# A change to a kernel

A Trainium2 kernel in raw Bass. Each change is traced through the code before it is run; then its result is given, and at the end why.

## The inputs

From the reference program:

~~~python
kernel_name = 'mk_seq_postln_d1_jaxref_r8_b1ae79'
_drawn_inputs = setup_inputs
def setup_inputs(seed: int=0):
    np.random.seed(seed)
    _w = jnp.asarray
    def _L0_attn_setup():
        import jax, jax.numpy as jnp
        import numpy as np
        D_MODEL = 256
        N_HEAD = 16
        HEAD_DIM = D_MODEL // N_HEAD
        SCALE = 1.0 / HEAD_DIM ** 0.5
        key = jax.random.key(seed)
        kx, kq, kk, kv, ko = jax.random.split(key, 5)
        std = 1.0 / np.sqrt(D_MODEL)
        return {'x': jax.random.normal(kx, (2, 256, D_MODEL), dtype=jnp.float32), 'w_q': jax.random.normal(kq, (D_MODEL, D_MODEL), dtype=jnp.float32) * std, 'w_k': jax.random.normal(kk, (D_MODEL, D_MODEL), dtype=jnp.float32) * std, 'w_v': jax.random.normal(kv, (D_MODEL, D_MODEL), dtype=jnp.float32) * std, 'w_o': jax.random.normal(ko, (D_MODEL, D_MODEL), dtype=jnp.float32) * std}
    _L0_attn_in = _L0_attn_setup()
    def _L0_ffn_setup():
        import math
        import jax, jax.numpy as jnp
        import numpy as np
        NUM_EXPERTS = 8
        TOP_K = 2
        CAP_FACTOR = 1.25
        D_MODEL = 256
        D_HIDDEN = 1024
        B, S = (4, 256)
        key = jax.random.key(seed)
        ks = jax.random.split(key, 6)
        x = jax.random.normal(ks[0], (B, S, D_MODEL), dtype=jnp.float32)
        gating_w = jax.random.normal(ks[1], (D_MODEL, NUM_EXPERTS), dtype=jnp.float32) * (1.0 / math.sqrt(D_MODEL))
        w1 = jax.random.normal(ks[2], (NUM_EXPERTS, D_MODEL, D_HIDDEN), dtype=jnp.float32) * (1.0 / math.sqrt(D_MODEL))
        b1 = jnp.zeros((NUM_EXPERTS, D_HIDDEN), dtype=jnp.float32)
        w2 = jax.random.normal(ks[3], (NUM_EXPERTS, D_HIDDEN, D_MODEL), dtype=jnp.float32) * (1.0 / math.sqrt(D_HIDDEN))
        b2 = jnp.zeros((NUM_EXPERTS, D_MODEL), dtype=jnp.float32)
        return {'x': x, 'gating_w': gating_w, 'w1': w1, 'b1': b1, 'w2': w2, 'b2': b2}
    _L0_ffn_in = _L0_ffn_setup()
    _d = {'L0_attn_x': _L0_attn_in['x'], 'L0_attn_w_q': _L0_attn_in['w_q'], 'L0_attn_w_k': _L0_attn_in['w_k'], 'L0_attn_w_v': _L0_attn_in['w_v'], 'L0_attn_w_o': _L0_attn_in['w_o'], 'L0_ffn_gating_w': _L0_ffn_in['gating_w'], 'L0_ffn_w1': _L0_ffn_in['w1'], 'L0_ffn_b1': _L0_ffn_in['b1'], 'L0_ffn_w2': _L0_ffn_in['w2'], 'L0_ffn_b2': _L0_ffn_in['b2']}
    _x0 = _d['L0_attn_x']
    _d['L0_attn_x'] = jax.random.normal(jax.random.fold_in(jax.random.key(seed), 1), (16, 256, 256), dtype=_x0.dtype)
    del _x0
    return _d
def setup_inputs(seed=0):
    import zlib
    import numpy as np
    out = dict(_drawn_inputs(seed))
    spreads = {'L0_ffn_b1': (0.0, 0.1), 'L0_ffn_b2': (0.0, 0.1)}
    factors = {}
    for name, (base, spread) in spreads.items():
        noise = np.random.default_rng([zlib.crc32(name.encode()), seed]).standard_normal(out[name].shape)
        drawn = base * np.exp(spread * noise) if base else spread * noise
        out[name] = jnp.asarray(drawn.astype(out[name].dtype))
    for name, factor in factors.items():
        out[name] = (out[name] * factor).astype(out[name].dtype)
    return out
~~~

## The kernel

This version passes the check below. Parts that the changes do not touch are left out, as marked.

~~~python
from contextlib import ExitStack
import concourse.bass as bass
from concourse import mybir
F32 = mybir.dt.float32
F32R = mybir.dt.float32r
BF16 = mybir.dt.bfloat16
I32 = mybir.dt.int32
U32 = mybir.dt.uint32
ALU = mybir.AluOpType
ACT = mybir.ActivationFunctionType
# ... lines 11 to 16 stand in the diff
    for semaphore, value in waits:
        engine.wait_ge(semaphore, value)
    engine.sem_inc(passed, 1)
def build(nc, x_d, wq_d, wk_d, wv_d, wo_d, gw_d, w1_d, b1_d, w2_d, b2_d, out_d):
    NB, S, D = x_d.shape
    T = NB * S
    R = 16
    H = D // R
    NE, _, FF = w1_d.shape
    TOPK = 2
    CAP = -(-(T * TOPK * 5) // (NE * 4))
    SCALE = R ** -0.5
    QC = S // P
    DK = D // P
    HH = P // R
    FT = FF // P
    BLK = CAP // P
    NC = BLK // QC
    C = QC * P
    TRASH = BLK * P
    x1_d = nc.dram_tensor("x1_rows", (T + TRASH, D), F32, kind="Internal").ap()
    acc_d = nc.dram_tensor("acc_rows", (T + TRASH, D), F32, kind="Internal").ap()
    list_d = nc.dram_tensor("slot_list", (NE * CAP, 2), I32, kind="Internal").ap()
# ... lines 40 to 42 left out
    list_v = list_d.rearrange("(e p j) w -> p e (j w)", e=NE, p=P)
    top = ExitStack()
    def sem(name, ctx=top):
        return ctx.enter_context(nc.semaphore(name))
    def sb(name, shape, dt=F32, ctx=top):
        return ctx.enter_context(nc.sbuf_tensor(name, shape, dt))
    with top:
        wide = [top.enter_context(nc.psum_tensor(f"wide{i}", [P, 2, 512], F32)) for i in range(2)]
        single = [top.enter_context(nc.psum_tensor(f"bank{i}", [P, 512], F32)) for i in range(4)]
        banks = [w[:, i, :] for w in wide for i in range(2)] + [s[:, :] for s in single]
        ident = sb("ident", [P, P])
        b1T = sb("b1T", [P, NE * FT])
        w1_raw = sb("w1_raw", [P, DK, FF])
# ... lines 56 to 61 stand in the diff
def due(turn, offset, count):
    n, rest = divmod(turn - offset, 8)
    return n if rest == 0 and 0 <= n < count else None
def pair_of(turn, offset, count):
    n, u = divmod(turn - offset, 8)
    return (n, u) if 0 <= n < count else None
def attention(nc, g):
# ... lines 69 to 75 stand in the diff
    QUADS = H // 4
    PAIRS = H // 2
    XB, SB, VB = 7, 3, 3
    HALF = P // 2
    KEYS = 3 * R
    ctx = ExitStack()
    with ctx:
        def sem(name):
            return ctx.enter_context(nc.semaphore(name))
        def sb(name, shape, dt=F32):
            return ctx.enter_context(nc.sbuf_tensor(name, shape, dt))
# ... lines 87 to 97 left out
        zrow = sb("zrow", [P, D])
        ones_f = sb("ones_f", [2, PAIRS, S])
        tok = sb("tok", [P, QC])
        x_sb = [sb(f"x_sb{i}", [P, QC, D]) for i in range(XB)]
        xT_f = sb("xT_f", [P, DK, S])
        xT_hi = [sb(f"xT_hi{i}", [P, DK, S], F32R) for i in range(2)]
# ... lines 104 to 110 stand in the diff
        mT_lo = sb("mT_lo", [H, S], F32R)
        probs = sb("probs", [P, 4, 2, QC, S])
        u_sb = sb("u_sb", [P, QUADS, S])
        rec = sb("rec", [P, QC, H])
        attn = sb("attn", [P, QC, D])
        aT_hi = sb("aT_hi", [P, DK, S], F32R)
# ... lines 117 to 136 left out
        ex = [sb(f"ex{i}", [P, QC, NE]) for i in range(2)]
        over = sb("over", [P, QC, NE])
        slot = [sb(f"slot{i}", [P, QC, NE]) for i in range(2)]
# ... lines 140 to 146 left out
        p2 = sb("p2", [P, QC, TOPK, 2])
        dest_f = sb("dest_f", [P, QC, TOPK])
        inv = sb("inv", [P, QC])
        minus_one = sb("minus_one", [P, QC])
        zsum_t, den_t, den2_t, inv_t = (sb(n, [P, QC]) for n in ("zsum_t", "den_t", "den2_t", "inv_t"))
        pick_t = sb("pick_t", [P, QC, TOPK, NE])
# ... lines 153 to 160 stand in the diff
        wT_ready, wT_hi_done, wT_lo_done = sem("wT_ready"), sem("wT_hi_done"), sem("wT_lo_done")
        b1_loaded, gate_loaded, b1T_ready, b1T_done, gate_done = (
# ... lines 163 to 169 left out
        stacked = [sem(f"stacked{i}") for i in range(SB)]
        s_ready, max_done = sem("s_ready"), sem("max_done")
        mT_ready, mT_hi_done, mT_lo_done, shift_in = sem("mT_ready"), sem("mT_hi_done"), sem("mT_lo_done"), sem("shift_in")
        st_ready, exp_done = sem("st_ready"), sem("exp_done")
# ... lines 174 to 186 left out
        inv_done, last_done = sem("inv_done"), sem("last_done")
        place_done = sem("place_done")
# ... lines 189 to 201 stand in the diff
        def bank(i, **kw):
            return banks[i].rearrange("p (a b) -> p a b", **kw)
        def from_bank(w, c):
            t = banks[WB[w]][:, c * D:c * D + D]
# ... lines 206 to 211 stand in the diff
            def load_x(n):
                sp.dma_start(x_sb[n % XB][:, :, :], x_v[n]).then_inc(x_loaded[n % XB], 16)
# ... lines 214 to 221 left out
            for st in stack:
                for x in range(2):
                    row = HALF * x + KEYS
                    sp.dma_start(st[row:row + 2, :, 1, :].bitcast(F32), ones_f[:, :, :]).then_inc(keys_ready, 16)
            for turn in range(LAST + 1):
# ... lines 227 to 232 left out
                if n is not None:
                    sp.wait_ge(mT_hi_done, n + 1)
                    sp.wait_ge(mT_lo_done, n + 1)
                    for x in range(2):
                        row = HALF * x + KEYS
                        for i, src in enumerate((mT_hi, mT_lo)):
                            sp.dma_start(stack[n % SB][row + i:row + i + 1, :, 0, :].bitcast(F32),
                                         src[PAIRS * x:PAIRS * (x + 1), :].bitcast(F32)).then_inc(shift_in, 16)
# ... lines 241 to 246 left out
                if n is not None:
                    sp.wait_ge(q_lo_done, n + 1)
                    if n >= SB:
                        sp.wait_ge(st_ready, PAIRS * (n - SB + 1))
                    sp.wait_ge(k_lo_done, n + 1)
                    for x in range(2):
                        rows = slice(HALF * x, HALF * (x + 1))
# ... lines 254 to 256 left out
                        dst = [stack[n % SB][HALF * x + t:HALF * x + KEYS:3].bitcast(F32) for t in range(3)]
                        pair = [d.rearrange("r u w t -> r u (w t)") for d in dst]
                        sp.dma_start(dst[0].rearrange("r u w t -> r (u w) t"), hi_hi[n % 2][rows].bitcast(F32)).then_inc(stacked[n % SB], 16)
                        sp.dma_start(pair[1], q_lo_k_hi).then_inc(stacked[n % SB], 16)
                        sp.dma_start(pair[2], q_hi_k_lo).then_inc(stacked[n % SB], 16)
# ... lines 262 to 276 stand in the diff
            pool.wait_ge(ident0, 1)
            nc.gpsimd.affine_select(out=ident[:, :], in_=ident[:, :], compare_op=ALU.not_equal, fill=1.0,
# ... lines 279 to 286 left out
            nc.gpsimd.iota(fill[:, :, :, 0], pattern=[[0, NE], [P, BLK]], base=T, channel_multiplier=1).then_inc(zeros_ready, 1)
# ... lines 288 to 291 left out
            nc.gpsimd.memset(expo[:, :], -0.5).then_inc(consts_ready, 1)
            nc.gpsimd.memset(minus_one[:, :], -1.0).then_inc(consts_ready, 1)
# ... lines 294 to 300 stand in the diff
                pool.wait_ge(slot_done, m + 1)
                pool.wait_ge(destf_done, m)
                for c in range(QC):
                    ins = nc.gpsimd.tensor_tensor(pick[:, c], hot[m % 2][:, c], s[:, c, :].unsqueeze(1).to_broadcast([P, TOPK, NE]), ALU.mult)
                ins.then_inc(pick_done, 1)
                pool.wait_ge(z4_done, m + 1)
                nc.gpsimd.tensor_tensor(z2[:, :, :], z4[:, :, 0:2], z4[:, :, 2:4], ALU.add).then_inc(z2_done, 1)
                pool.wait_ge(pick_done, m + 1)
                nc.gpsimd.tensor_tensor(p4[:, :, :, :], pick[:, :, :, 0:4], pick[:, :, :, 4:8], ALU.add).then_inc(p4_done, 1)
                pool.wait_ge(z2_done, m + 1)
                nc.gpsimd.tensor_tensor(zsum[:, :], z2[:, :, 0], z2[:, :, 1], ALU.add).then_inc(zsum_done, 1)
                pool.wait_ge(p4_done, m + 1)
                nc.gpsimd.tensor_tensor(p2[:, :, :, :], p4[:, :, :, 0:2], p4[:, :, :, 2:4], ALU.add).then_inc(p2_done, 1)
                pool.wait_ge(zsum_done, m + 1)
                pool.wait_ge(den2_done, m)
                nc.gpsimd.tensor_scalar(den[:, :], zsum[:, :], 1e-8, 1.0, ALU.mult, ALU.add).then_inc(den_done, 1)
                pool.wait_ge(ixf_done, m + 1)
                pool.wait_ge(dest_done, m)
                nc.gpsimd.tensor_scalar(base_f[:, :, :], ixf[m % 2][:, :, :], float(CAP), None, ALU.mult).then_inc(base_done, 1)
                pool.wait_ge(p2_done, m + 1)
                nc.gpsimd.tensor_tensor(dest_f[:, :, :], p2[:, :, :, 0], p2[:, :, :, 1], ALU.add).then_inc(destf_done, 1)
# ... lines 322 to 336 stand in the diff
                nc.gpsimd.tensor_tensor(it[:, :, :, 1].bitcast(F32), e[:, :, 0:TOPK], inv[:, :].unsqueeze(2).to_broadcast([P, QC, TOPK]),
                                        ALU.mult).then_inc(weight_done, 1)
                pool.wait_ge(token_done, m + 1)
# ... lines 340 to 354 stand in the diff
                    pool.wait_ge(mv_done, m + 1)
                    pool.wait_ge(x1_done, m)
                    nc.gpsimd.tensor_scalar(veps[:, :], mv[:, :, 1], EPS, None, ALU.add).then_inc(veps_done, 1)
# ... lines 358 to 370 left out
                if n is not None:
                    pool.wait_ge(xT_hi_done, n + 1)
                    nc.gpsimd.tensor_tensor(xT_lo[n % 2][:, :, :], xT_f[:, :, :], xT_hi[n % 2][:, :, :].bitcast(F32),
                                            ALU.subtract).then_inc(xT_lo_done, 1)
# ... lines 375 to 379 left out
                m = due(turn, X1T + 1, TAIL)
                if m is not None:
# ... lines 382 to 394 stand in the diff
                act.wait_ge(xT_ready, n + 1)
                act.wait_ge(xT_lo_done, n)
                nc.scalar.activation(xT_f[:, :, :], bank(BC, a=DK), ACT.Copy).then_inc(xT_copied, 1)
            for w in range(4):
                act.wait_ge(wT_ready, w + 1)
                for c in range(DK):
# ... lines 401 to 405 left out
            nc.scalar.activation(b1T[:, :], banks[0][:, 0:NE * FT], ACT.Copy).then_inc(b1T_done, 1)
            act.wait_ge(gate_loaded, 16)
            nc.scalar.activation(gate_hi[:, :, :, :], gate_raw[:, :, :].unsqueeze(2).to_broadcast([P, DK, GW // NE, NE]),
                                 ACT.Copy).then_inc(gate_done, 1)
            def qk_hi(n, w, ready, done):
                act.wait_ge(ready, n + 1)
                if n >= 2:
                    act.wait_ge(stacked[(n - 2) % SB], 96 * ((n - 2) // SB + 1))
                nc.scalar.activation(qk[n % 2][:, :, QK_HI[w], :], bank(BC, a=G), ACT.Copy).then_inc(done, 1)
            def u_copy(n, half):
                act.wait_ge(pv_ready, QUADS * n + 2 * half + 2)
                act.wait_ge(uT_ready, n)
                nc.scalar.activation(u_sb[:, 2 * half:2 * half + 2, :], bank(BU, a=2), ACT.Copy).then_inc(u_done, 1)
            for turn in range(LAST + 1):
                p = pair_of(turn, ST0, NB)
                if p is not None:
                    i = PAIRS * p[0] + p[1]
# ... lines 423 to 431 stand in the diff
                        act.wait_ge(weight_done, m - 1)
                    nc.scalar.activation(ex[m % 2][:, :, :], dmx[:, :, :], ACT.Exp).then_inc(ex_done, 1)
# ... lines 434 to 444 left out
                if n is not None:
# ... lines 446 to 448 left out
                    nc.scalar.activation(mT_hi[:, :], banks[BB][0:H, 0:S], ACT.Copy).then_inc(mT_hi_done, 1)
# ... lines 450 to 460 left out
                if m is not None:
                    act.wait_ge(aT_ready, m + 1)
                    act.wait_ge(o_ready, m)
                    nc.scalar.activation(aT_hi[:, :, :], bank(BA, a=DK), ACT.Copy).then_inc(aT_hi_done, 1)
                m = due(turn, X1T, NB)
                if m is not None:
                    act.wait_ge(x1T_ready, m + 1)
                    act.wait_ge(x1T_lo_done, m)
                    if m < TAIL:
                        nc.scalar.activation(x1T_f[:, :, :], bank(BB, a=DK), ACT.Copy).then_inc(x1T_copied, 1)
                    else:
                        act.wait_ge(lg_ready, m)
                        nc.scalar.activation(x1T_hi[:, :, :], bank(BB, a=DK), ACT.Copy).then_inc(x1T_hi_done, 1)
# ... lines 474 to 483 left out
                if n is not None:
                    qk_hi(n, 0, q_ready, q_hi_done)
# ... lines 486 to 491 stand in the diff
            for w in range(4):
                dve.wait_ge(wT_hi_done, w + 1)
                for c in range(DK):
                    ins = nc.vector.tensor_tensor(by_feature(wT_lo, w, c), from_bank(w, c),
                                                  by_feature(wT_hi, w, c).bitcast(F32), ALU.subtract)
                ins.then_inc(wT_lo_done, 1)
            dve.wait_ge(gate_done, 1)
            nc.vector.tensor_tensor(gate_lo[:, :, :, :], gate_raw[:, :, :].unsqueeze(2).to_broadcast([P, DK, GW // NE, NE]),
                                    gate_hi[:, :, :, :].bitcast(F32), ALU.subtract).then_inc(gate_done, 1)
# ... lines 501 to 503 left out
            def qk_lo(n, w, hi_done, lo_done):
                dve.wait_ge(hi_done, n + 1)
                nc.vector.tensor_tensor(qk[n % 2][:, :, QK_LO[w], :], bank(BC, a=G),
                                        qk[n % 2][:, :, QK_HI[w], :].bitcast(F32), ALU.subtract).then_inc(lo_done, 1)
# ... lines 508 to 533 left out
            def chosen(m):
                dve.wait_ge(mx_done, m + 1)
                dve.wait_ge(ex_done, m)
                nc.vector.tensor_tensor(dmx[:, :, :], mx[:, :, :], mx[:, :, 0:1].to_broadcast([P, QC, NE]),
# ... lines 538 to 548 stand in the diff
                ins.then_inc(hot_done, 1)
                dve.wait_ge(hot_done, m + 1)
                dve.wait_ge(pos_ready, m)
                dve.wait_ge(seen_done, m)
                nc.vector.tensor_tensor(mask[:, :, :], hot[m % 2][:, :, 0, :], hot[m % 2][:, :, 1, :], ALU.add).then_inc(mask_done, 1)
                dve.wait_ge(mask_done, m + 1)
                nc.vector.tensor_tensor(seen_t[:, :], seen[m % 2][:, :], mask[:, 0, :], ALU.add).then_inc(seen_mid, 1)
                dve.wait_ge(seen_mid, m + 1)
                nc.vector.tensor_tensor(seen[1 - m % 2][:, :], seen_t[:, :], mask[:, 1, :], ALU.add).then_inc(seen_done, 1)
            def slots(m):
                pos = banks[BC][:, 0:QC * NE].rearrange("p (c e) -> p c e", c=QC)
                dve.wait_ge(pos_ready, m + 1)
                dve.wait_ge(slot_done, m)
# ... lines 562 to 571 stand in the diff
                for c in range(QC):
# ... lines 573 to 579 stand in the diff
                nc.vector.tensor_reduce(dest_t[:, :, :], pick_t[:, :, :, :], X, ALU.add).then_inc(last_done, 1)
# ... lines 581 to 588 stand in the diff
                nc.vector.reciprocal(inv_t[:, :], den2_t[:, :]).then_inc(last_done, 1)
                dve.wait_ge(last_done, step + 8)
                nc.vector.tensor_tensor(it[:, :, :, 1].bitcast(F32), e[:, :, 0:TOPK], inv_t[:, :].unsqueeze(2).to_broadcast([P, QC, TOPK]),
                                        ALU.mult).then_inc(weight_done, 1)
                dve.wait_ge(token_done, m + 1)
                nc.vector.tensor_scalar(tok[:, :], tok[:, :], float(S), None, ALU.add).then_inc(tok_done, 1)
            for turn in range(LAST + 1):
                p = pair_of(turn, S0, NB)
                if p is not None:
                    n, u = p
                    dve.wait_ge(s_ready, PAIRS * n + u + 1)
# ... lines 600 to 612 stand in the diff
                    qk_lo(n, 0, q_hi_done, q_lo_done)
# ... lines 614 to 619 stand in the diff
                m = due(turn, LN, NB)
# ... lines 621 to 628 left out
                    ins.then_inc(mv_done, 1)
# ... lines 630 to 640 stand in the diff
                    nc.vector.tensor_tensor(aT_lo[:, :, :], bank(BA, a=DK), aT_hi[:, :, :].bitcast(F32),
                                            ALU.subtract).then_inc(aT_lo_done, 1)
                m = due(turn, O + 1, NB)
                if m is not None:
# ... lines 645 to 647 left out
                    nc.vector.tensor_tensor(y[:, :, :], bank(BA, a=QC), x_sb[m % XB][:, :, :], ALU.add).then_inc(y_done, 1)
                m = due(turn, X1T, NB)
                if m is not None and m >= TAIL:
                    dve.wait_ge(x1T_hi_done, m + 1)
                    nc.vector.tensor_tensor(x1T_lo[:, :, :], bank(BB, a=DK), x1T_hi[:, :, :].bitcast(F32),
                                            ALU.subtract).then_inc(x1T_lo_done, 1)
# ... lines 654 to 659 stand in the diff
            for w in range(4):
                pe.wait_ge(w_loaded[w], 16)
                for c in range(DK):
                    for r in range(QC):
                        ins = nc.tensor.transpose(banks[WB[w]][:, c * D + r * P:c * D + r * P + P],
# ... lines 665 to 674 left out
            nc.tensor.transpose(banks[0][:, 0:NE * FT], b1_raw[:, :], ident[0:NE * FT, 0:NE * FT]).then_inc(b1T_ready, 1)
# ... lines 676 to 693 left out
            def by_row_tile(bk, src_hi, src_lo, w, c):
                return product(banks[bk][:, c * D:c * D + D], split_pairs(
                    lambda i: src_hi[:, i, c * P:c * P + P], lambda i: src_lo[:, i, c * P:c * P + P],
                    lambda i: wT_hi[:, w, i, :], lambda i: wT_lo[:, w, i, :]))
            def scores(n, u):
                st, i = stack[n % SB], PAIRS * n + u
                if i == 0:
# ... lines 701 to 725 stand in the diff
                pe.wait_ge(exp_done, PAIRS * n + 2 * t + 2)
# ... lines 727 to 739 left out
            for turn in range(LAST + 1):
# ... lines 741 to 747 left out
                if n is not None:
                    pe.wait_ge(max_done, PAIRS * (n + 1))
# ... lines 750 to 850 left out
def experts(nc, g):
    x1_d, acc_d, list_v, w1_d, w2_d, b2_d = g["x1_d"], g["acc_d"], g["list_v"], g["w1_d"], g["w2_d"], g["b2_d"]
    NE, FT, D, DK, FF, C, BLK, NC, QC = g["NE"], g["FT"], g["D"], g["DK"], g["FF"], g["C"], g["BLK"], g["NC"], g["QC"]
# ... lines 854 to 860 stand in the diff
        def sem(name):
# ... lines 862 to 872 stand in the diff
        h_hi = [sb(f"h_hi{i}", [P, FT, C], F32R) for i in range(3)]
# ... lines 874 to 883 stand in the diff
        added = [sem(f"added{c}") for c in range(NC)]
        BZ, BO, BT = (0, 1, 2, 3), (4, 5), (6, 7)
        def bank(i, **kw):
            return banks[i].rearrange("p (a b) -> p a b", **kw)
# ... lines 888 to 896 stand in the diff
                sp.wait_ge(w2_hi_done, PARTS * e)
                sp.wait_ge(w2_lo_done, PARTS * e)
                sp.dma_start(w2_raw[:, :, :], w2_d[e].rearrange("(f p) d -> p f d", p=P)).then_inc(w2_loaded, 16)
            for c in range(NC):
                sp.wait_ge(added[c], 16 * QC * NE)
        @block.gpsimd
        def _(pool):
            pool.wait_ge(lists_loaded, 16)
            def gather(e, c):
                n = NC * e + c
                if n >= NC:
                    pool.wait_ge(gT_ready, n - NC + 1)
                for r in range(QC):
                    nc.gpsimd.indirect_dma_start(
                        out=rows[c][:, r, :], out_offset=None, in_=x1_d,
                        in_offset=bass.IndirectOffsetOnAxis(ap=lists[:, e, QC * c + r, 0:1], axis=0)).then_inc(gathered[c], 16)
            def add_back(e, c):
                pool.wait_ge(ow_done, QC * (NC * e + c + 1))
                if c == 0 and e > 0:
                    for i in range(NC):
                        pool.wait_ge(added[i], 16 * QC * e)
                for r in range(QC):
# ... lines 919 to 925 stand in the diff
                    gather((n + AHEAD) // NC, (n + AHEAD) % NC)
                add_back(n // NC, n % NC)
        @block.scalar
        def _(act):
            def split_w1(e):
                act.wait_ge(w1_loaded, 16 * (e + 1))
                act.wait_ge(z_ready, PAIRS * NC * e)
                for i in range(PARTS):
                    f = slice(i * (FF // PARTS), (i + 1) * (FF // PARTS))
                    nc.scalar.activation(w1_hi[:, :, f], w1_raw[:, :, f], ACT.Copy).then_inc(w1_hi_done, 1)
            def split_w2(e):
                act.wait_ge(w2_loaded, 16 * (e + 1))
                act.wait_ge(eo_ready, NC * e)
                for i in range(PARTS):
                    f = slice(i * (FT // PARTS), (i + 1) * (FT // PARTS))
                    nc.scalar.activation(w2_hi[:, f, :], w2_raw[:, f, :], ACT.Copy).then_inc(w2_hi_done, 1)
            def rows_hi(e, c):
                n = NC * e + c
                act.wait_ge(gT_ready, n + 1)
                if not (isinstance(n, int) and n < 3):
                    act.wait_ge(z_ready, PAIRS * (n - 1))
                nc.scalar.activation(g_hi[HBUF[c]][:, :, :], bank(BT[c % 2], a=DK), ACT.Copy).then_inc(g_hi_done, 1)
# ... lines 948 to 967 left out
        def _(dve):
            def split_w1(e):
# ... lines 970 to 974 left out
            def split_w2(e):
# ... lines 976 to 1007 left out
        def _(pe):
# ... lines 1009 to 1018 left out
            def layer1(e, c):
                n = NC * e + c
                pe.wait_ge(g_lo_done, n + 1)
                G_hi, G_lo = g_hi[HBUF[c]], g_lo[HBUF[c]]
                for m in range(PAIRS):
                    if c == 0 and m % (PAIRS // PARTS) == 0:
                        pe.wait_ge(w1_lo_done, PARTS * e + m // (PAIRS // PARTS) + 1)
                    if not (isinstance(n, int) and n == 0):
                        pe.wait_ge(h_done, PAIRS * (n - 1) + m + 1)
                    for i in range(2):
                        f = slice((2 * m + i) * P, (2 * m + i + 1) * P)
                        out = bank(BZ[m], a=2)[:, i, :]
                        for k in range(DK):
                            nc.tensor.matmul(out, w1_hi[:, k, f], G_hi[:, k, :], start=(k == 0), stop=False)
                            nc.tensor.matmul(out, w1_hi[:, k, f], G_lo[:, k, :], start=False, stop=False)
                            ins = nc.tensor.matmul(out, w1_lo[:, k, f], G_hi[:, k, :], start=False, stop=(k == DK - 1))
                    ins.then_inc(z_ready, 1)
            def layer2(e, c):
# ... lines 1037 to 1040 left out
                for r in range(QC):
                    rs = slice(r * P, r * P + P)
                    out = bank(BO[c % 2], a=QC)[:, r, :]
                    for f in range(FT):
                        if r == 0 and c == 0 and f % (FT // PARTS) == 0:
                            pe.wait_ge(w2_lo_done, PARTS * e + f // (FT // PARTS) + 1)
                        if r == 0 and f % 2 == 0:
                            pe.wait_ge(h_lo_done, PAIRS * n + f // 2 + 1)
# ... lines 1049 to 1053 left out
def expert_order(engine, NE, NC, take_in, layer1, layer2, split_w1, split_w2):
    def split(fn, e):
        if fn:
            fn(e)
    def body(e, last):
        for c in range(NC):
# ... lines 1060 to 1063 left out
            if c + 1 < NC:
                layer1(e, c + 1)
            elif not last:
                layer1(e + 1, 0)
            if c + 1 == NC - 1 and not last:
                split(split_w1, e + 1)
# ... lines 1070 to 1080 stand in the diff
    acc_d, out_d, T, D = g["acc_d"], g["out_d"], g["T"], g["D"]
    GROUP = 4
# ... lines 1083 to 1087 left out
        def sem(name):
            return ctx.enter_context(nc.semaphore(name))
        def sb(name, shape, dt=F32):
            return ctx.enter_context(nc.sbuf_tensor(name, shape, dt))
# ... lines 1092 to 1161 left out
~~~

## The check

Each version is built for the chip and then run in the instruction-level simulator with its race detector on. The run must end, and the outputs must be finite and agree with the reference within bounds. A version can fail by a data race, a semaphore race, a deadlock, NaN or inf, wrong values, a read of memory that it has not written, or a refusal by the build. The simulator fills memory that was never written with NaN and refuses most reads of bytes that still belong to an earlier tile.

## Change 1, to the kernel above

~~~diff
--- before.py
+++ after.py
@@ -11,6 +11,7 @@
 X = mybir.AxisListType.X
 P = 128
 EPS = 1e-5
+PARTS = 2
 GW = 128
 HBUF = (0, 1, 0, 1, 2)
 def wait_apart(engine, passed, *waits):
@@ -56,6 +57,15 @@
         w2_raw = sb("w2_raw", [P, FT, D])
         expo = sb("expo", [P, QC])
         w1_loaded, w2_loaded, b2_loaded = sem("w1_loaded"), sem("w2_loaded"), sem("b2_loaded")
+        w1_hi_done, w1_lo_done, w2_hi_done, w2_lo_done = sem("w1_hi_done"), sem("w1_lo_done"), sem("w2_hi_done"), sem("w2_lo_done")
+        list0_loaded, lists_loaded = sem("list0_loaded"), sem("lists_loaded")
+        gathered = [sem(f"gathered{c}") for c in range(NC)]
+        stack = [sb(f"stack{i}", [P, H // 2, 2, S], F32R) for i in range(3)]
+        space = [t[:, :, :, :].rearrange("p u w t -> p (u w t)") for t in stack]
+        w1_hi, w1_lo = (space[1][:, i * DK * FF:(i + 1) * DK * FF].rearrange("p (k f) -> p k f", k=DK) for i in range(2))
+        w2_hi, w2_lo = (space[2][:, i * FT * D:(i + 1) * FT * D].rearrange("p (f d) -> p f d", f=FT) for i in range(2))
+        rows = [space[0][:, c * QC * D:(c + 1) * QC * D].bitcast(F32).rearrange("p (r d) -> p r d", r=QC) for c in range(NC)]
+        lists = space[0][:, NC * QC * D:NC * QC * D + NE * BLK * 2].bitcast(I32).rearrange("p (e j w) -> p e j w", e=NE, w=2)
         attention(nc, locals())
         experts(nc, locals())
         last_norm(nc, locals())
@@ -69,7 +79,7 @@
     (x_v, x1_v, acc_v, list_v, x1_d, acc_d, list_d) = (
         g["x_v"], g["x1_v"], g["acc_v"], g["list_v"], g["x1_d"], g["acc_d"], g["list_d"])
     NB, S, D, T, R, H = g["NB"], g["S"], g["D"], g["T"], g["R"], g["H"]
-    QC, DK, HH, NE, FT, CAP, BLK = g["QC"], g["DK"], g["HH"], g["NE"], g["FT"], g["CAP"], g["BLK"]
+    QC, DK, HH, NE, FT, FF, CAP, BLK = g["QC"], g["DK"], g["HH"], g["NE"], g["FT"], g["FF"], g["CAP"], g["BLK"]
     SCALE, TRASH, TOPK = g["SCALE"], g["TRASH"], g["TOPK"]
     banks, wide, ident, b1T, expo = g["banks"], g["wide"], g["ident"], g["b1T"], g["expo"]
     G = H // HH
@@ -104,7 +114,7 @@
         xT_lo = [sb(f"xT_lo{i}", [P, DK, S], F32R) for i in range(2)]
         qk = [sb(f"qk{i}", [P, G, 6, S], F32R) for i in range(2)]
         hi_hi = [t[:, :, :, :].rearrange("p g a t -> p (g a t)").rearrange("p (j z t) -> p j z t", z=3, t=S)[:, :, 0, :] for t in qk]
-        stack = [sb(f"stack{i}", [P, PAIRS, 2, S], F32R) for i in range(SB)]
+        stack, lists = g["stack"], g["lists"]
         v_aug = [sb(f"v_aug{i}", [P, QC, H, 32]) for i in range(VB)]
         negm = [sb(f"negm{i}", [P, QC, 2, PAIRS]) for i in range(2)]
         mT_hi = sb("mT_hi", [H, S], F32R)
@@ -153,8 +163,8 @@
         base_t, dest_t = (sb(n, [P, QC, TOPK]) for n in ("base_t", "dest_t"))
         place = sb("place", [P, QC, TOPK])
         base_f = sb("base_f", [P, QC, TOPK])
-        dest = [sb(f"dest{i}", [P, QC, TOPK], I32) for i in range(2)]
-        item = [sb(f"item{i}", [P, QC, TOPK, 2], I32) for i in range(2)]
+        dest = [sb(f"dest{i}", [P, QC, TOPK], I32) for i in range(4)]
+        item = [sb(f"item{i}", [P, QC, TOPK, 2], I32) for i in range(4)]
         ident0, ident_ready, consts_ready, zeros_ready, filled, tok_done = (
             sem("ident0"), sem("ident_ready"), sem("consts_ready"), sem("zeros_ready"), sem("filled"), sem("tok_done"))
         w_loaded = [sem(f"w_loaded{w}") for w in range(4)]
@@ -189,13 +199,14 @@
         zsum_done, den_done, den2_done, weight_done = sem("zsum_done"), sem("den_done"), sem("den2_done"), sem("weight_done")
         pick_done, destf_done, base_done, dest_done, token_done = (
             sem("pick_done"), sem("destf_done"), sem("base_done"), sem("dest_done"), sem("token_done"))
-        listed = [sem(f"listed{i}") for i in range(2)]
+        listed = [sem(f"listed{i}") for i in range(4)]
         SQ, SD = wide
         BU, BA, BB, BC = 4, 5, 6, 7
         XT, Q, K, V, ST_IN, S0, MT, ST0, PV0 = 0, 2, 4, 8, 7, 12, 20, 23, 25
-        UT, AT, O, LN, X1, X1T, LG, CH, POS, LIST = 35, 37, 38, 41, 45, 46, 49, 54, 55, 59
+        UT, AT, O, LN, X1, X1T, LG, CH, POS, LIST = 35, 37, 38, 41, 45, 46, 49, 52, 54, 58
         LAST = 8 * (NB - 1) + LIST + 2
-        TAIL = NB - 2
+        TAIL, LTAIL = NB - 2, NB - 4
+        ALONE, LEFT = ST0 - S0, PAIRS * (NB - 1) + S0 - ST0 + PAIRS + 1
         WB = (4, 5, 6, 2)
         Q_HI, K_LO, Q_LO, K_HI = range(4)
         QK_HI, QK_LO = (Q_HI, K_HI), (Q_LO, K_LO)
@@ -206,6 +217,10 @@
             return t.rearrange("p (x h r) -> p x h r", h=HH // 2, r=R) if w < 2 else t
         def by_feature(t, w, c):
             return t[:, w, c].rearrange("p (x r h) -> p x h r", h=HH // 2, r=R) if w < 2 else t[:, w, c]
+        def score_banks(i):
+            return SD if i < ALONE and i % 2 else SQ
+        def shifted_banks(i):
+            return SQ if i >= LEFT and i % 2 else SD
         block = ctx.enter_context(nc.Block())
         @block.sync
         def _(sp):
@@ -262,15 +277,19 @@
                 if turn == 40:
                     sp.wait_ge(zeros_ready, 2)
                     sp.dma_start(list_v, fill[:, :, :, :].rearrange("p e j w -> p e (j w)")).then_inc(filled, 16)
+                if turn == 8 * (NB - 1) + MT + 2:
+                    sp.dma_start(g["w1_raw"][:, :, :], g["w1_d"][0].rearrange("(c p) f -> p c f", p=P)).then_inc(g["w1_loaded"], 16)
+                    sp.dma_start(g["w2_raw"][:, :, :], g["w2_d"][0].rearrange("(f p) d -> p f d", p=P)).then_inc(g["w2_loaded"], 16)
                     zeros = zrow[:, :].unsqueeze(1).to_broadcast([P, BLK, D])
                     sp.dma_start(x1_d[T:T + TRASH, :].rearrange("(j p) d -> p j d", p=P), zeros).then_inc(filled, 16)
                     sp.dma_start(acc_d[T:T + TRASH, :].rearrange("(j p) d -> p j d", p=P), zeros).then_inc(filled, 16)
-                    sp.dma_start(g["w1_raw"][:, :, :], g["w1_d"][0].rearrange("(c p) f -> p c f", p=P)).then_inc(g["w1_loaded"], 16)
-                    sp.dma_start(g["w2_raw"][:, :, :], g["w2_d"][0].rearrange("(f p) d -> p f d", p=P)).then_inc(g["w2_loaded"], 16)
             for i in range(2):
                 sp.wait_ge(x1_stored[i], 32 * (NB // 2))
-                sp.wait_ge(listed[i], 16 * QC * TOPK * (NB // 2))
+            for i in range(4):
+                sp.wait_ge(listed[i], 16 * QC * TOPK * (NB // 4))
             sp.wait_ge(filled, 48)
+            sp.dma_start(lists[:, 0].rearrange("p j w -> p (j w)"), list_v[:, 0]).then_inc(g["list0_loaded"], 16)
+            sp.dma_start(lists[:, 1:].rearrange("p e j w -> p e (j w)"), list_v[:, 1:]).then_inc(g["lists_loaded"], 16)
         @block.gpsimd
         def _(pool):
             nc.gpsimd.memset(ident[:, :], 0.0).then_inc(ident0, 1)
@@ -294,7 +313,7 @@
             nc.gpsimd.memset(seen[0][:, :], 0.0).then_inc(consts_ready, 1)
             pool.wait_ge(consts_ready, 6)
             def entries(m):
-                e, s, it = ex[m % 2], slot[m % 2], item[m % 2]
+                e, s, it = ex[m % 2], slot[m % 2], item[m % 4]
                 pool.wait_ge(ex_done, m + 1)
                 pool.wait_ge(den_done, m)
                 nc.gpsimd.tensor_tensor(z4[:, :, :], e[:, :, 0:4], e[:, :, 4:8], ALU.add).then_inc(z4_done, 1)
@@ -322,15 +341,15 @@
                 pool.wait_ge(den_done, m + 1)
                 pool.wait_ge(inv_done, m)
                 nc.gpsimd.tensor_tensor(den2[:, :], den[:, :], e[:, :, 1], ALU.add).then_inc(den2_done, 1)
-                if m >= 2:
-                    pool.wait_ge(listed[m % 2], 16 * QC * TOPK * (m // 2))
+                if m >= 4:
+                    pool.wait_ge(listed[m % 4], 16 * QC * TOPK * (m // 4))
                 pool.wait_ge(tok_done, m + 1)
                 nc.gpsimd.tensor_copy(it[:, :, :, 0], tok[:, :].unsqueeze(2).to_broadcast([P, QC, TOPK])).then_inc(token_done, 1)
                 pool.wait_ge(destf_done, m + 1)
                 pool.wait_ge(base_done, m + 1)
                 nc.gpsimd.tensor_tensor(place[:, :, :], dest_f[:, :, :], base_f[:, :, :], ALU.add).then_inc(place_done, 1)
                 pool.wait_ge(place_done, m + 1)
-                nc.gpsimd.tensor_copy(dest[m % 2][:, :, :], place[:, :, :]).then_inc(dest_done, 1)
+                nc.gpsimd.tensor_copy(dest[m % 4][:, :, :], place[:, :, :]).then_inc(dest_done, 1)
                 pool.wait_ge(den2_done, m + 1)
                 nc.gpsimd.tensor_tensor(inv[:, :], den2[:, :], minus_one[:, :], ALU.pow).then_inc(inv_done, 1)
                 pool.wait_ge(inv_done, m + 1)
@@ -340,15 +359,15 @@
                 nc.gpsimd.tensor_scalar(tok[:, :], tok[:, :], float(S), None, ALU.add).then_inc(tok_done, 1)
             def into_lists(m, c):
                 if m == 0 and c == 0:
-                    pool.wait_ge(filled, 48)
+                    pool.wait_ge(filled, 16)
                 pool.wait_ge(dest_done, m + 1)
                 pool.wait_ge(token_done, m + 1)
                 pool.wait_ge(weight_done, m + 1)
                 for k in range(TOPK):
                     nc.gpsimd.indirect_dma_start(
-                        out=list_d, out_offset=bass.IndirectOffsetOnAxis(ap=dest[m % 2][:, c, k:k + 1], axis=0),
-                        in_=item[m % 2][:, c, k, :], in_offset=None, bounds_check=NE * CAP - 1,
-                        oob_is_err=False).then_inc(listed[m % 2], 16)
+                        out=list_d, out_offset=bass.IndirectOffsetOnAxis(ap=dest[m % 4][:, c, k:k + 1], axis=0),
+                        in_=item[m % 4][:, c, k, :], in_offset=None, bounds_check=NE * CAP - 1,
+                        oob_is_err=False).then_inc(listed[m % 4], 16)
             for turn in range(LAST + 1):
                 m = due(turn, LN + 1, NB)
                 if m is not None:
@@ -382,13 +401,18 @@
                     pool.wait_ge(x1T_hi_done, m + 1)
                     nc.gpsimd.tensor_tensor(x1T_lo[:, :, :], x1T_f[:, :, :], x1T_hi[:, :, :].bitcast(F32),
                                             ALU.subtract).then_inc(x1T_lo_done, 1)
-                m = due(turn, LIST, TAIL)
+                m = due(turn, LIST, LTAIL)
                 if m is not None:
                     entries(m)
                 for c in range(QC):
                     m = due(turn, LIST + 1 + c, NB)
                     if m is not None:
                         into_lists(m, c)
+            pool.wait_ge(g["list0_loaded"], 16)
+            for r in range(QC):
+                nc.gpsimd.indirect_dma_start(
+                    out=g["rows"][0][:, r, :], out_offset=None, in_=x1_d,
+                    in_offset=bass.IndirectOffsetOnAxis(ap=lists[:, 0, r, 0:1], axis=0)).then_inc(g["gathered"][0], 16)
         @block.scalar
         def _(act):
             def xT_copy(n):
@@ -423,9 +447,9 @@
                     act.wait_ge(st_ready, i + 1)
                     if i >= 4:
                         act.wait_ge(pv_ready, (i - 4) // 2 + 1)
-                    nc.scalar.activation(probs[:, i % 4].rearrange("p x c t -> p x (c t)"), SD[:, :, :], ACT.Exp,
+                    nc.scalar.activation(probs[:, i % 4].rearrange("p x c t -> p x (c t)"), shifted_banks(i)[:, :, :], ACT.Exp,
                                          scale=SCALE).then_inc(exp_done, 1)
-                m = due(turn, CH, NB)
+                m = due(turn, CH + 1, NB)
                 if m is not None:
                     act.wait_ge(dmx_done, m + 1)
                     if m >= 2:
@@ -486,6 +510,15 @@
                 n = due(turn, K, NB)
                 if n is not None:
                     qk_hi(n, 1, k_ready, k_hi_done)
+            act.wait_ge(st_ready, PAIRS * NB)
+            act.wait_ge(g["w1_loaded"], 16)
+            for i in range(PARTS):
+                f = slice(i * (FF // PARTS), (i + 1) * (FF // PARTS))
+                nc.scalar.activation(g["w1_hi"][:, :, f], g["w1_raw"][:, :, f], ACT.Copy).then_inc(g["w1_hi_done"], 1)
+            act.wait_ge(g["w2_loaded"], 16)
+            for i in range(PARTS):
+                f = slice(i * (FT // PARTS), (i + 1) * (FT // PARTS))
+                nc.scalar.activation(g["w2_hi"][:, f, :], g["w2_raw"][:, f, :], ACT.Copy).then_inc(g["w2_hi_done"], 1)
         @block.vector
         def _(dve):
             nc.vector.memset(ones_f[:, :, :], 1.0).then_inc(ones_ready, 1)
@@ -538,11 +571,13 @@
                                         ALU.subtract).then_inc(dmx_done, 1)
                 dve.wait_ge(ix_done, m + 1)
                 if m >= 2:
-                    dve.wait_ge(base_done, m - 1)
+                    dve.wait_ge(base_done, min(m - 1, LTAIL))
+                if m >= LTAIL + 2:
+                    dve.wait_ge(last_done, 8 * (m - 1 - LTAIL))
                 nc.vector.tensor_copy(ixf[m % 2][:, :, :], ix[:, :, 0:TOPK]).then_inc(ixf_done, 1)
                 dve.wait_ge(ixf_done, m + 1)
                 if m >= 2:
-                    dve.wait_ge(pick_done, m - 1)
+                    dve.wait_ge(pick_done, min(m - 1, LTAIL))
                 for c in range(QC):
                     ins = nc.vector.tensor_tensor(hot[m % 2][:, c], iota_e[:, :].unsqueeze(1).to_broadcast([P, TOPK, NE]),
                                                   ixf[m % 2][:, c, :].unsqueeze(2).to_broadcast([P, TOPK, NE]), ALU.is_equal)
@@ -562,10 +597,10 @@
                 nc.vector.tensor_scalar(over[:, :, :], pos, float(CAP), float(NE * CAP), ALU.is_ge, ALU.mult).then_inc(over_done, 1)
                 dve.wait_ge(over_done, m + 1)
                 if m >= 2:
-                    dve.wait_ge(pick_done, m - 1)
+                    dve.wait_ge(pick_done, min(m - 1, LTAIL))
                 nc.vector.tensor_tensor(slot[m % 2][:, :, :], pos, over[:, :, :], ALU.add).then_inc(slot_done, 1)
             def last_entries(m):
-                e, it = ex[m % 2], item[m % 2]
+                e, it = ex[m % 2], item[m % 4]
                 dve.wait_ge(ex_done, m + 1)
                 nc.vector.tensor_reduce(zsum_t[:, :], e[:, :, :], X, ALU.add).then_inc(last_done, 1)
                 dve.wait_ge(slot_done, m + 1)
@@ -573,7 +608,7 @@
                     nc.vector.tensor_tensor(pick_t[:, c], hot[m % 2][:, c], slot[m % 2][:, c, :].unsqueeze(1).to_broadcast([P, TOPK, NE]),
                                             ALU.mult).then_inc(last_done, 1)
                 nc.vector.tensor_scalar(base_t[:, :, :], ixf[m % 2][:, :, :], float(CAP), None, ALU.mult).then_inc(last_done, 1)
-                step = 8 * (m - TAIL)
+                step = 8 * (m - LTAIL)
                 dve.wait_ge(last_done, step + 1)
                 nc.vector.tensor_scalar(den_t[:, :], zsum_t[:, :], 1e-8, 1.0, ALU.mult, ALU.add).then_inc(last_done, 1)
                 dve.wait_ge(last_done, step + 3)
@@ -581,8 +616,8 @@
                 dve.wait_ge(last_done, step + 5)
                 nc.vector.tensor_tensor(den2_t[:, :], den_t[:, :], e[:, :, 1], ALU.add).then_inc(last_done, 1)
                 dve.wait_ge(last_done, step + 6)
-                dve.wait_ge(listed[m % 2], 16 * QC * TOPK * (m // 2))
-                nc.vector.tensor_tensor(dest[m % 2][:, :, :], dest_t[:, :, :], base_t[:, :, :], ALU.add).then_inc(dest_done, 1)
+                dve.wait_ge(listed[m % 4], 16 * QC * TOPK * (m // 4))
+                nc.vector.tensor_tensor(dest[m % 4][:, :, :], dest_t[:, :, :], base_t[:, :, :], ALU.add).then_inc(dest_done, 1)
                 dve.wait_ge(tok_done, m + 1)
                 nc.vector.tensor_copy(it[:, :, :, 0], tok[:, :].unsqueeze(2).to_broadcast([P, QC, TOPK])).then_inc(token_done, 1)
                 dve.wait_ge(last_done, step + 7)
@@ -600,13 +635,13 @@
                     if u == 0 and n >= 2:
                         dve.wait_ge(mT_ready, n - 1)
                     nc.vector.tensor_reduce(negm[n % 2][:, :, :, u].rearrange("p c x -> p x c"),
-                                            SQ[:, :, :].rearrange("p x (c t) -> p x c t", c=QC), X, ALU.max,
+                                            score_banks(PAIRS * n + u)[:, :, :].rearrange("p x (c t) -> p x c t", c=QC), X, ALU.max,
                                             negate=True).then_inc(max_done, 1)
                 m = due(turn, POS + 1, NB)
                 if m is not None:
                     slots(m)
                 m = due(turn, POS + 2, NB)
-                if m is not None and m >= TAIL:
+                if m is not None and m >= LTAIL:
                     last_entries(m)
                 n = due(turn, Q + 1, NB)
                 if n is not None:
@@ -614,6 +649,11 @@
                 n = due(turn, K + 1, NB)
                 if n is not None:
                     qk_lo(n, 1, k_hi_done, k_lo_done)
+                n = due(turn, MT, NB)
+                if n is not None:
+                    dve.wait_ge(mT_hi_done, n + 1)
+                    nc.vector.tensor_tensor(mT_lo[:, :], banks[BB][0:H, 0:S], mT_hi[:, :].bitcast(F32),
+                                            ALU.subtract).then_inc(mT_lo_done, 1)
                 m = due(turn, CH, NB)
                 if m is not None:
                     chosen(m)
@@ -630,11 +670,6 @@
                 m = due(turn, UT, NB)
                 if m is not None:
                     heads_out(m)
-                n = due(turn, MT, NB)
-                if n is not None:
-                    dve.wait_ge(mT_hi_done, n + 1)
-                    nc.vector.tensor_tensor(mT_lo[:, :], banks[BB][0:H, 0:S], mT_hi[:, :].bitcast(F32),
-                                            ALU.subtract).then_inc(mT_lo_done, 1)
                 m = due(turn, AT, NB)
                 if m is not None:
                     dve.wait_ge(aT_hi_done, m + 1)
@@ -654,6 +689,16 @@
                 m = due(turn, LG + 1, NB)
                 if m is not None:
                     largest(m)
+            for i in range(PARTS):
+                f = slice(i * (FF // PARTS), (i + 1) * (FF // PARTS))
+                dve.wait_ge(g["w1_hi_done"], i + 1)
+                nc.vector.tensor_tensor(g["w1_lo"][:, :, f], g["w1_raw"][:, :, f], g["w1_hi"][:, :, f].bitcast(F32),
+                                        ALU.subtract).then_inc(g["w1_lo_done"], 1)
+            for i in range(PARTS):
+                f = slice(i * (FT // PARTS), (i + 1) * (FT // PARTS))
+                dve.wait_ge(g["w2_hi_done"], i + 1)
+                nc.vector.tensor_tensor(g["w2_lo"][:, f, :], g["w2_raw"][:, f, :], g["w2_hi"][:, f, :].bitcast(F32),
+                                        ALU.subtract).then_inc(g["w2_lo_done"], 1)
         @block.tensor
         def _(pe):
             pe.wait_ge(ident_ready, 1)
@@ -701,25 +746,31 @@
                     pe.wait_ge(b1T_done, 1)
                 if u == 0:
                     pe.wait_ge(stacked[n % SB], 96 * (n // SB + 1))
-                pe.wait_ge(max_done, i)
+                if i == 1:
+                    pe.wait_ge(wT_lo_done, 4)
+                pe.wait_ge(max_done, max(i - 1, 0) if i < ALONE else i)
+                out = score_banks(i)
                 for c in range(QC):
                     for x in range(2):
                         k = slice(HALF * x, HALF * x + KEYS)
-                        ins = nc.tensor.matmul(SQ[:, x, c * S:c * S + S], st[k, u, 0, c * P:c * P + P], st[k, u, 1, :],
+                        ins = nc.tensor.matmul(out[:, x, c * S:c * S + S], st[k, u, 0, c * P:c * P + P], st[k, u, 1, :],
                                                start=True, stop=True, tile_position=(HALF * x, 0))
                 ins.then_inc(s_ready, 1)
             def shifted_scores(n, u):
                 st, i = stack[n % SB], PAIRS * n + u
                 if i == 0:
                     pe.wait_ge(keys_ready, 16 * 2 * SB)
-                    pe.wait_ge(wT_lo_done, 4)
+                    pe.wait_ge(max_done, ALONE)
                 if u == 0:
                     pe.wait_ge(shift_in, 64 * (n + 1))
-                pe.wait_ge(exp_done, i)
+                pe.wait_ge(exp_done, i - 1 if i > LEFT else i)
+                out = shifted_banks(i)
+                if out is SQ:
+                    pe.wait_ge(max_done, PAIRS * NB)
                 for c in range(QC):
                     for x in range(2):
                         k = slice(HALF * x, HALF * x + KEYS + 2)
-                        ins = nc.tensor.matmul(SD[:, x, c * S:c * S + S], st[k, u, 1, c * P:c * P + P], st[k, u, 0, :],
+                        ins = nc.tensor.matmul(out[:, x, c * S:c * S + S], st[k, u, 1, c * P:c * P + P], st[k, u, 0, :],
                                                start=True, stop=True, tile_position=(HALF * x, 0))
                 ins.then_inc(st_ready, 1)
             def pv(n, t):
@@ -854,7 +905,6 @@
     banks, ident, b1T, w1_raw, w2_raw = g["banks"], g["ident"], g["b1T"], g["w1_raw"], g["w2_raw"]
     w1_loaded, w2_loaded = g["w1_loaded"], g["w2_loaded"]
     AHEAD = 4
-    PARTS = 2
     PAIRS = FT // 2
     ctx = ExitStack()
     with ctx:
@@ -862,11 +912,8 @@
             return ctx.enter_context(nc.semaphore(name))
         def sb(name, shape, dt=F32):
             return ctx.enter_context(nc.sbuf_tensor(name, shape, dt))
-        w1_hi, w1_lo = sb("w1_hi", [P, DK, FF], F32R), sb("w1_lo", [P, DK, FF], F32R)
-        w2_hi, w2_lo = sb("w2_hi", [P, FT, D], F32R), sb("w2_lo", [P, FT, D], F32R)
+        w1_hi, w1_lo, w2_hi, w2_lo, lists, rows = g["w1_hi"], g["w1_lo"], g["w2_hi"], g["w2_lo"], g["lists"], g["rows"]
         b2_all = sb("b2_all", [P, NE, D])
-        lists = sb("lists", [P, NE, BLK, 2], I32)
-        rows = [sb(f"rows{c}", [P, QC, D]) for c in range(NC)]
         g_hi = [sb(f"g_hi{i}", [P, DK, C], F32R) for i in range(3)]
         g_lo = [sb(f"g_lo{i}", [P, DK, C], F32R) for i in range(3)]
         h = [sb(f"h{i}", [P, 2, C]) for i in range(2)]
@@ -874,10 +921,9 @@
         h_lo = [sb(f"h_lo{i}", [P, FT, C], F32R) for i in range(3)]
         o_b = [sb(f"o_b{i}", [P, QC, D]) for i in range(2)]
         o_w = [sb(f"o_w{c}", [P, QC, D]) for c in range(NC)]
-        lists_loaded, b2_loaded = sem("lists_loaded"), g["b2_loaded"]
-        w1_hi_done, w1_lo_done, w2_hi_done, w2_lo_done = sem("w1_hi_done"), sem("w1_lo_done"), sem("w2_hi_done"), sem("w2_lo_done")
+        lists_loaded, b2_loaded, gathered = g["lists_loaded"], g["b2_loaded"], g["gathered"]
+        w1_hi_done, w1_lo_done, w2_hi_done, w2_lo_done = g["w1_hi_done"], g["w1_lo_done"], g["w2_hi_done"], g["w2_lo_done"]
         act_passed = sem("act_passed")
-        gathered = [sem(f"gathered{c}") for c in range(NC)]
         gT_ready, g_hi_done, g_lo_done = sem("gT_ready"), sem("g_hi_done"), sem("g_lo_done")
         z_ready, h_done, h_hi_done, h_lo_done = sem("z_ready"), sem("h_done"), sem("h_hi_done"), sem("h_lo_done")
         eo_ready, ob_done, ow_done = sem("eo_ready"), sem("ob_done"), sem("ow_done")
@@ -888,9 +934,10 @@
         block = ctx.enter_context(nc.Block())
         @block.sync
         def _(sp):
-            sp.dma_start(lists[:, :, :, :].rearrange("p e j w -> p e (j w)"), list_v).then_inc(lists_loaded, 16)
+            sp.wait_ge(gT_ready, 1)
             sp.dma_start(b2_all[:, :, :].rearrange("p e d -> p (e d)"), b2_d.rearrange("e d -> (e d)").partition_broadcast(P)).then_inc(b2_loaded, 16)
             for e in range(1, NE):
+                sp.wait_ge(gT_ready, NC * (e - 1) + 3)
                 sp.wait_ge(w1_hi_done, PARTS * e)
                 sp.wait_ge(w1_lo_done, PARTS * e)
                 sp.dma_start(w1_raw[:, :, :], w1_d[e].rearrange("(c p) f -> p c f", p=P)).then_inc(w1_loaded, 16)
@@ -919,7 +966,7 @@
                     nc.gpsimd.indirect_dma_start(
                         out=acc_d, out_offset=bass.IndirectOffsetOnAxis(ap=lists[:, e, QC * c + r, 0:1], axis=0),
                         in_=o_w[c][:, r, :], in_offset=None, compute_op=ALU.add).then_inc(added[c], 16)
-            for n in range(AHEAD):
+            for n in range(1, AHEAD):
                 gather(n // NC, n % NC)
             for n in range(NE * NC):
                 if n + AHEAD < NE * NC:
@@ -1070,11 +1117,9 @@
             layer2(e, c)
         if not last:
             split(split_w2, e + 1)
-    split(split_w1, 0)
-    split(split_w2, 0)
     take_in(0, 0)
+    layer1(0, 0)
     take_in(0, 1)
-    layer1(0, 0)
     for e in range(NE):
         body(e, e == NE - 1)
 def last_norm(nc, g):
~~~

### Trace

1. Hunks in order.
- `PARTS = 2` becomes global.
- `stack` moves to `build`. Views over it: `w1_hi/lo` on stack 1, `w2_hi/lo` on stack 2, `rows` and `lists` on stack 0. The semaphores `w*_done`, `list0_loaded`, `lists_loaded` and `gathered` become top level.
- `dest`, `item` and `listed` go from 2 to 4.
- CH, POS and LIST become 52, 54, 58; `LTAIL` is 12; `ALONE` and `LEFT` choose SQ or SD.
- SP: the x1/acc zero fills and the weight loads move to turn 142; list loads come at the end.
- Pool: modulus 4, `filled` 16, first gather moved in. ACT: the score bank, the exp at CH+1, expert 0 splits. DVE: wait bounds, the mT block moved up, expert 0 low parts. PE: alternating score banks.
- Experts: views in place of buffers, two `gT_ready` waits on SP, gathers from 1, a new opening order.

2. Sizes. NB=16, S=D=256, H=16, PAIRS=8, QC=DK=2, FT=8, FF=1024, NE=8, CAP=1280, BLK=10, NC=5. One stack has 8*2*256 = 4096 words per partition. `w1_hi` and `w1_lo` take 2*2048 = 4096, and w2 the same, so both fit exactly. `rows` takes 5*512 = 2560 words, and `lists` 160 more, ending at 2720. No view overlaps another. Attention gains about 96 bytes. The experts' visible buffers come to about 151 KiB, below the usable size the Trainium skill gives (about 208 KiB). The buffers of `last_norm` are left out, so that total cannot be formed.

3. When is a stack dead? Sequence 15 uses stack 0, 14 stack 2, 13 stack 1. ACT runs `act.wait_ge(st_ready, PAIRS * NB)`, i.e. 128, before writing `w1_hi` and `w2_hi`. That is the last shifted score, and the Trainium skill states that matmuls start and complete in program order; the plain scores of n=15 come earlier through max and mT. DVE's low parts wait for the high parts. Stack 0 is overwritten by SP after every `listed[i]` reaches 16*2*2*4 = 256; the entries of m=15 descend from its attention output, so from those scores. Closed.

4. First gather. `lists[:, 0]` lands under `list0_loaded`, the rest under `lists_loaded`, one DMA each. Before them SP waits for x1 stores, all scatters and `filled` 48. Pool waits `list0_loaded` 16, then issues two gathers, making `gathered[0]` 32, and `range(1, AHEAD)` skips that one. Could a later reader of expert 0's weights race with list 0? Its output depends on the gather, which followed Pool's wait. Closed.

5. `filled`. Could the new `pool.wait_ge(filled, 16)` at turn 59 be met by the zero fills? They are issued at SP turn 142. By then SP has waited `mT_hi_done` for late sequences, which rest on Pool's `xT_lo_done` for those sequences, issued by Pool near turn 121, after its wait at 59. Only the list fill can supply that 16. At the end 48 is the total of all three.

6. Score banks. ALONE = 23-12 = 11; LEFT = 120+12-23+8+1 = 118. Plain scores 0..10 alternate SQ, SD. i=1 first touches SD, whose bank 2 held weight transposes (`WB[3]`=2), and waits `wT_lo_done` 4. i=2 waits `max_done` 1, freeing SQ; i=10 waits 9, which covers i=8; i=11 waits 11, which covers i=10. Shifted 0 writes SD after `max_done` 11, covering i=9. SD is then left to shifted scores.

7. The far end. Shifted 118 is in SD after `exp_done` 118. 119 takes SQ after `exp_done` 118 and `max_done` 128. 120 takes SD after 119, so exp 118 has finished; 121 takes SQ after exp 119; 127 follows the same rule. Does waiting for 128 maxima block? The last plain score and max are at turn 139, and shifted 119 is at turn 142. Both readers use the same selectors, `score_banks` and `shifted_banks`. The row tiles x=0 and 1 still go to different banks.

8. Turn offsets. For m: largest at 8m+50, chosen 8m+52, ex 8m+53, pos 8m+54, slots 8m+55, entries 8m+58. Chosen needs `pos_ready` m (turn 8m+46), `ex_done` m (8m+45), and `base_done`, `pick_done` m-1 (8m+42): all earlier. Bank BC keeps its cyclic order XT 0, Q 2, K 4, pos 6; pos moved from residue 7 to 6, still after K m+6 (8m+52) and before XT m+7 (8m+56). The PE guards are left out, but the counts this order needs are unchanged. mT sits at residue 4, now the same as chosen, and goes first on DVE; the dependent exp moves to the next turn, so no in-turn wait is reversed.

9. Tail takeover. Pool does m=0..11, DVE 12..15. `last_done` gains 1+2+1+1+1+1+1 = 8 per trip, with step 0, 8, 16, 24. At chosen(13) `base_done` 12 protects `ixf[1]`; at chosen(14) `last_done` 8 protects `ixf[0]`, `hot[0]` and `slot[0]`; at 15 it is 16. For m=12 `listed[0]` must be 192, the scatters of 0, 4, 8; for 15 `listed[3]` must be 192. The waits bounded by LTAIL never ask for more than Pool's 12 increments.

10. Can DVE's `dest_done` for m=12 satisfy Pool's wait for m=11? The DVE trip is at turn 152; Pool's entries(11) are at 146 and its list waits at 147 and 148. The DVE line waits `listed[0]` only, and `tok_done` comes after it. y(14) on DVE at 151 reuses `y`, which x1(13) read at 149. The lines that say who computes x1 and how y is guarded are left out. The printed lines show a six-turn gap as at the old takeover (169 against 163), but do not prove an order. `token_done` and `weight_done` do follow `tok_done` 13. This stays as a residual risk.

11. Slots of 4. Pool waits `listed[m % 4]` before writing `item`, and its `dest` copy follows on the queue. DVE waits before `dest`, then writes `item`. Each scatter uses the same index, so the addresses and the semaphore agree.

12. Experts. Expert 0 splits are gone from both ACT and DVE through the shared order, while their 2+2 increments already came in attention; `PARTS * e` counts still match. The opening becomes take_in 0, layer1 0, take_in 1, the same for every engine. `g_hi` buffer 0 is reused at n=2 without a `z_ready` wait; `gT_ready` 3 is still after layer1(0,0) on PE. SP's `gT_ready` 5(e-1)+3 is reached in expert e-1, before split e needs the load in its body at c=3. No cycle.

13. Operands. The new activations are fp32 to F32R in SBUF, and the subtractions have SBUF inputs both starting at partition 0. The indirect gather is on Pool. All are legal forms.

14. Weighing. The riskiest new access is the reuse of stack memory for expert weights, closed by `act.wait_ge(st_ready, PAIRS * NB)`. The alternating banks close on counts. Only the `dest_done` handover rests on unseen lines, a possible semaphore race. The forecast is a pass.

Verdict before the run: it passes the check (chance of passing: 76 in 100).

### Result

The version passed the check.

## Why change 1 passed

A near version deadlocked:

~~~text
DeadlockException: Deadlock detected!
simulate(): machine quiescent with 6 timeline(s) still parked — deadlock:
  Core 0: DVE is stuck at I-3717 (TensorCopy, kernel.py:575): base_done (Sem214) is 12 and must be >= 13. Everything found on this core that adds to it has run; PL I-1334 (TensorScalarPtr, kernel.py:338) is the last in program order.
  Core 0: PE is stuck at I-7662 (EventSemaphore, just before kernel.py:846): seen_done (Sem197) is 14 and must be >= 15. DVE I-3729 (TensorTensor, kernel.py:590) would add 1, but comes 7 instructions after I-3717, where DVE is stuck; 1 more instruction would add to it.
[cut]
~~~

From that version to this one:

~~~diff
--- before.py
+++ after.py
@@ -572,9 +572,11 @@
                 dve.wait_ge(ix_done, m + 1)
                 if m >= 2:
-                    dve.wait_ge(base_done, m - 1)
+                    dve.wait_ge(base_done, min(m - 1, LTAIL))
+                if m >= LTAIL + 2:
+                    dve.wait_ge(last_done, 8 * (m - 1 - LTAIL))
                 nc.vector.tensor_copy(ixf[m % 2][:, :, :], ix[:, :, 0:TOPK]).then_inc(ixf_done, 1)
                 dve.wait_ge(ixf_done, m + 1)
                 if m >= 2:
-                    dve.wait_ge(pick_done, m - 1)
+                    dve.wait_ge(pick_done, min(m - 1, LTAIL))
                 for c in range(QC):
                     ins = nc.vector.tensor_tensor(hot[m % 2][:, c], iota_e[:, :].unsqueeze(1).to_broadcast([P, TOPK, NE]),
@@ -596,5 +598,5 @@
                 dve.wait_ge(over_done, m + 1)
                 if m >= 2:
-                    dve.wait_ge(pick_done, m - 1)
+                    dve.wait_ge(pick_done, min(m - 1, LTAIL))
                 nc.vector.tensor_tensor(slot[m % 2][:, :, :], pos, over[:, :, :], ALU.add).then_inc(slot_done, 1)
             def last_entries(m):
~~~

It could most easily have broken where DVE takes over `last_entries`. `due(turn, LIST, LTAIL)` with `LTAIL` = 12 leaves Pool 12 trips of `entries`, so `base_done` and `pick_done` end at 12. `chosen(m)` still runs to m = 15.

`dve.wait_ge(base_done, min(m - 1, LTAIL))` never asks for more than 12. For the slots that DVE itself now reads, `dve.wait_ge(last_done, 8 * (m - 1 - LTAIL))` stands in: 8 at m = 14 and 16 at m = 15. Each trip of `last_entries` adds 8 and lies earlier on DVE's queue.

The near version kept `m - 1`. At m = 14 it asked for 13, as the message says: DVE I-3717 (TensorCopy, the write of `ixf`) has `base_done` at 12 and needs 13, and everything that adds to it has run. PE, waiting for `seen_done` 15, only follows, since DVE I-3729 sits behind I-3717. The two `pick_done` waits asked for the same 13 and would likely have stuck next (not run).

In the passing kernel before the change `m - 1` was safe: `TAIL` = 14 gave Pool 14 trips, and m = 15 asks for 14. The rule, from code and message: a wait may not exceed its semaphore's total increments.

The trace in hindsight. The forecast was right. Step 9 decided it: it recounted 12 Pool increments, 8 per DVE trip, and waits of 8 and 16. Step 14 is false in "Only the `dest_done` handover rests on unseen lines": step 2 also lacks the buffers of `last_norm` for its total, and step 8 the PE guards, so at least three places do. The other numbers recount correctly. Steps 2 and 8 rested on left-out lines. The result settles that the space suffices, and that the checker found neither a race on BC nor one at the `dest_done` handover of step 10; it does not settle these for a chip.

To carry over. When a change moves loop trips from one engine to another, recount the total increments of each semaphore the first engine raised against the largest value still waited for, and check that the reads now done by the second engine have their own wait before the slot is reused.
